# A change to a kernel

A Trainium2 kernel in raw Bass. Each change is traced through the code before it is run; then its result is given, and at the end why.

## The inputs

From the reference program:

~~~python
kernel_name = 'mk_adaln_d2_jaxref_r8_c6f0e7'
~~~

The reference program's inputs, by name, type and shape:

~~~text
L0_attn_x: float32 [1, 2048, 128]
L0_attn_delta: float32 [128, 2, 1]
L0_attn_alpha: float32 [128, 2, 1]
L0_attn_beta: float32 [128, 2, 1]
L0_attn_gamma: float32 [128, 2]
L0_attn_omega: float32 [128]
L0_ffn_norm_w: float32 [128]
L0_ffn_wq: float32 [128, 2048]
L0_ffn_keys: float32 [8, 32, 2, 128]
L0_ffn_expert_down: float32 [1024, 128]
L0_ffn_expert_up: float32 [1024, 128]
L0_c: float32 [1, 128]
L0_wmod: float32 [128, 768]
L1_attn_W_qkv: float32 [128, 384]
L1_attn_b_qkv: float32 [384]
L1_attn_ln_w: float32 [128]
L1_attn_ln_b: float32 [128]
L1_ffn_wqkv: float32 [2, 128, 1536]
L1_ffn_q_scale: float32 [2, 64]
L1_ffn_k_scale: float32 [2, 64]
L1_ffn_wo: float32 [2, 512, 128]
L1_ffn_ln_g: float32 [2, 128]
L1_ffn_ln_b: float32 [2, 128]
L1_ffn_w1: float32 [2, 128, 682]
L1_ffn_b1: float32 [2, 682]
L1_ffn_w2: float32 [2, 341, 128]
L1_ffn_b2: float32 [2, 128]
L1_c: float32 [1, 128]
L1_wmod: float32 [128, 768]
~~~

## The kernel

This version passes the check below. Parts that the changes do not touch are left out, as marked.

~~~python
from contextlib import ExitStack
import numpy as np
import concourse.bass as bass
from concourse import mybir
from concourse.alu_op_type import AluOpType as ALU
ACT = mybir.ActivationFunctionType
AX_X = mybir.AxisListType.X
F32 = mybir.dt.float32
BF16 = mybir.dt.bfloat16
P = 128
T = 2048
D = 128
TILE = 128
NT = T // TILE
CH = 512
NC = T // CH
CT = CH // TILE
EPS = 1e-5
EH, NK, TOPK = 8, 32, 16
NE = NK * NK
# ... lines 21 to 23 left out
LAYERS, H, DH, WIN = 2, 8, 64, 64
# ... lines 25 to 27 left out
HID = D * 4 * 2 // 3
HB = [(0, P), (P, P), (2 * P, HID - 2 * P)]
MASKED = -1e37
LOWEST = -3.0e38
def build(nc, x, delta, alpha, beta, gamma, omega, norm_w, wq, keys, e_down, e_up, c0, wmod0,
          w_qkv, b_qkv, ln_w, ln_b, wqkv, q_scale, k_scale, wo, ln_g, ln_bb, w1, b1, w2, b2,
          c1, wmod1, rotary, out):
    with ExitStack() as ctx:
        def sb(name, shape, dt=F32):
            return ctx.enter_context(nc.sbuf_tensor(name, shape, dt))
        def sem(name):
            return ctx.enter_context(nc.semaphore(name))
        PS = ctx.enter_context(nc.psum_tensor("PS", [P, 8 * CH], F32))
        def bank(b, n=CH):
            return PS[:, b * CH:b * CH + n]
        arena = sb("arena", [P, 9 * NE])
        def carve(start, *shape):
            n = int(np.prod(shape))
            v = arena[:, start:start + n]
            return v.rearrange("p (a b) -> p a b", a=shape[0]) if len(shape) == 2 else v
        x_tok = sb("x_tok", [P, NT, D])
        XT = sb("XT", [P, T])
        HT = sb("HT", [P, T])
        ZA = sb("ZA", [P, 1 + T])
        ZB = sb("ZB", [P, 1 + T])
        ident = sb("ident", [P, P])
        ident_bf = sb("ident_bf", [P, P], BF16)
        center = sb("center", [P, P])
        mean = sb("mean", [P, P])
        cols = sb("cols", [P, 64])
        mod_raw = sb("mod_raw", [P, 12])
        mod = sb("mod", [P, 12])
# ... lines 60 to 63 left out
        eps_c = sb("eps_c", [P, 1])
# ... lines 65 to 69 left out
        wqT = flat[:, 2 * EH * D:4 * EH * D].rearrange("p (a b) -> p a b", a=2 * EH)
        keysT = carve(6 * NE + 4 * D, 4 * P)
        fold = sb("fold", [P, 2 * EH * NK])
# ... lines 73 to 79 left out
        w1_s = sb("w1_s", [P, LAYERS, 2 * HID])
        w2_s = sb("w2_s", [P, LAYERS, 3, D])
        b1_s = sb("b1_s", [P, LAYERS, 6])
# ... lines 83 to 87 left out
        sq_s = sb("sq_s", [P, 2, CH])
        rstd = sb("rstd", [P, 2, CH])
        nrm = sb("nrm", [P, 2, CH])
        h2 = sb("h2", [P, 2, CH])
        START = 8
# ... lines 93 to 102 left out
        CD, CA, CB, CG, CO, CN, CBQ, CBK, CLW, CLB, CC = 0, 2, 4, 6, 8, 9, 10, 11, 12, 13, 14
        CLG, CLBB, CB2 = 16, 18, 20
# ... lines 105 to 136 left out
        mod_ready, mod_done, sig_ready, silc_ready = count("mod_ready mod_done sig_ready silc_ready")
        xT_ps, xT_done, tr_ps, tr_done = count("xT_ps xT_done tr_ps tr_done")
        fold_ps, fold_done, rot_ready = count("fold_ps fold_done rot_ready")
        cen_ready, sq_ready, var_ready, ln_ready = count("cen_ready sq_ready var_ready ln_ready")
        rstd_ready, nrm_ready, aff_ready = count("rstd_ready nrm_ready aff_ready")
        y_ready, silu_ready, x1_done = count("y_ready silu_ready x1_done")
        h2sq_ready, ms_ready, rmsln_ready, rms_ready, xn_done = count("h2sq_ready ms_ready rmsln_ready rms_ready xn_done")
# ... lines 144 to 147 left out
        score_ps, score_ready, ctx_ps, ctx_done, x3_done = count("score_ps score_ready ctx_ps ctx_done x3_done")
# ... lines 149 to 152 left out
        pT_ps, pT_ready, pTo_ready, pTw_ready, pv_ps, pn_ready = count("pT_ps pT_ready pTo_ready pTw_ready pv_ps pn_ready")
        kw_ready, v0_ready, vw_ready, oT_ready, wo_ps, zb_done = count("kw_ready v0_ready vw_ready oT_ready wo_ps zb_done")
        zs_ready, up_ps, gate_ready, hh_ready, down_ps, za_done = count("zs_ready up_ps gate_ready hh_ready down_ps za_done")
# ... lines 156 to 161 stand in the diff
        srt = sb("srt", [P, 2 * EH, TOPK])
        cand = sb("cand", [P, EH, CAND])
# ... lines 164 to 166 left out
        sums = carve(0, 4, NE)
# ... lines 168 to 194 left out
        zs = carve(3 * NE, 2, CH)
        gate = carve(0, 3, CH)
        hh = carve(3 * CH, 3, CH)
        fin = carve(4 * NE, 2, CH)
        def turns(eng, base, ahead, step):
            looped = (NT - ahead) // 2
            with eng.Fori(0, looped) as p:
                for u in range(2):
# ... lines 203 to 211 stand in the diff
            return buf[rows, bass.ds(off, n)]
        def place(h):
            return (h % 2) * (H // 2) + h // 2
        def scores_of(h):
            o = (place(h) // 2) * CH + (place(h) % 2) * KEYS
            return PS[:, o:o + KEYS]
# ... lines 218 to 221 left out
        def _(sp):
# ... lines 223 to 235 left out
            for l in range(LAYERS):
                sp.dma_start(wo_s[:, l, :, :], wo[l].rearrange("(n p) d -> p n d", p=P)).then_inc(ld_w1, 16)
                sp.dma_start(w2_s[:, l, 0:2, :], w2[l, 0:2 * P, :].rearrange("(n p) d -> p n d", p=P)).then_inc(ld_w1, 16)
                sp.dma_start(w2_s[0:tail, l, 2, :], w2[l, 2 * P:HID, :]).then_inc(ld_w1, 16)
            sp.dma_start(w1_s[:, :, :], w1.rearrange("l p n -> p l n")).then_inc(ld_w1, 16)
            for dst, src in small[EARLY:]:
                sp.dma_start(dst, src, allow_slow_non_contiguous=True).then_inc(ld_late, 16)
# ... lines 243 to 246 left out
            sp.wait_ge(stored, 16 * NC)
# ... lines 248 to 250 left out
        def _(pool):
# ... lines 252 to 310 left out
            for l in range(LAYERS):
# ... lines 312 to 331 left out
                def keep_window(t, u):
# ... lines 333 to 336 left out
                    nc.gpsimd.tensor_copy(kT[DH:P, 1 - u, :, 0:WIN], kT[DH:P, u, :, TILE:KEYS]).then_inc(kw_ready, 1)
# ... lines 338 to 366 left out
        def _(act):
            A = nc.scalar
            for dst, src in small[0:EARLY]:
                act.dma_start(dst, src, allow_slow_non_contiguous=True).then_inc(ld_early, 16)
            for c in range(NC):
                act.wait_ge(xT_ps, START + c + 1)
                A.copy(XT[:, c * CH:(c + 1) * CH], bank(c)).then_inc(xT_done, 1)
            act.wait_ge(ld_early, N_EARLY)
            A.activation(silc[:, :], cols[:, CC:CC + 2], ACT.Silu).then_inc(silc_ready, 1)
            A.activation(sig[:, :], cols[:, CD:CD + 4], ACT.Sigmoid).then_inc(sig_ready, 1)
# ... lines 377 to 426 stand in the diff
                A.copy(xn[:, u, :], cols_at(HT, off, TILE)).then_inc(xn_ready, 1)
            def copy_sim(t, u):
                act.wait_ge(sim_ps, t + (START + 1))
                act.wait_ge(kept_ready, t * EH + (START - EH))
                A.copy(sims[:, u, :], bank(u)).then_inc(sim_ready, 1)
            def gelu(t, u):
                act.wait_ge(hid_ps, t + (START + 1))
                act.wait_ge(hidw_ready, t + (START - 1))
                A.activation(gelu_s[:, u, :], PS[:, 2 * CH:4 * CH], ACT.Gelu).then_inc(gelu_ready, 1)
            A.copy(xn[:, 0, :], HT[:, 0:TILE]).then_inc(xn_ready, 1)
            act.wait_ge(sim_ps, START + 1)
            A.copy(sims[:, 0, :], bank(0)).then_inc(sim_ready, 1)
            A.copy(xn[:, 1, :], HT[:, TILE:2 * TILE]).then_inc(xn_ready, 1)
            gelu(0, 0)
            def peer(t, u, off, left):
                if left >= 1:
                    copy_sim(t + 1, 1 - u)
                if left >= 2:
                    copy_xn(t + 2, u, off + 2 * TILE)
                if left >= 1:
# ... lines 447 to 453 stand in the diff
                A.copy(hc[:, u, :], cols_at(HT, off, TILE)).then_inc(hc_ready, 1)
            def bias_qk(t, u):
                act.wait_ge(qkv_ps, t + (START + 1))
                act.wait_ge(score_ps, t + START)
                A.activation(q1[:, u, :], bank(u)[:, 0:TILE], ACT.Identity, bias=cols[:, CBQ:CBQ + 1])
                A.activation(k1[:, u, :], bank(u)[:, TILE:2 * TILE], ACT.Identity,
                             bias=cols[:, CBK:CBK + 1]).then_inc(qk_ready, 1)
            act.wait_ge(aff_ready, START + 3 * NC)
            A.copy(hc[:, 0, :], HT[:, 0:TILE]).then_inc(hc_ready, 1)
            A.copy(hc[:, 1, :], HT[:, TILE:2 * TILE]).then_inc(hc_ready, 1)
            bias_qk(0, 0)
            def band_attend(t, u, off, left):
                if left >= 1:
                    bias_qk(t + 1, 1 - u)
                if left >= 2:
                    copy_hc(t + 2, u, off + 2 * TILE)
                act.wait_ge(ctx_ps, t + (START + 1))
# ... lines 471 to 479 stand in the diff
                def shifted(t, u, off):
                    act.wait_ge(v2_ps, t + (START - 1))
                    plain(act)
                    A.copy(hc[0:DH, u, :], cols_at(ZA, off + 1, TILE, slice(0, DH)))
                    A.copy(hc[DH:P, u, :], cols_at(ZA, off, TILE, slice(DH, P))).then_inc(hs_ready, 1)
                def squares(t):
                    act.wait_ge(qk2_ps, t + (START + 1))
                    act.wait_ge(sssum_ready, t + START)
                    A.activation(sq2[:, INNER:2 * INNER], bank(5), ACT.Square).then_inc(sqk_ready, 1)
                    act.wait_ge(rot0_ready, t + (START + 1))
                    A.activation(sq2[:, 0:INNER], bank(4), ACT.Square).then_inc(sq2_ready, 1)
                def copy_v(t, u):
                    act.wait_ge(v2_ps, t + (START + 1))
                    act.wait_ge(vw_ready, t + (START - 1))
                    A.copy(v2[:, u, :], bank(7)).then_inc(v2_ready, 1)
                def inv_norms(t):
                    act.wait_ge(ss_ready, t + (START + 1))
                    A.activation(lnss[:, :], ss[:, :], ACT.Ln).then_inc(lnss_ready, 1)
# ... lines 498 to 500 left out
                    A.activation(rr[:, :], lnss[:, :], ACT.Exp, scale=-0.5).then_inc(r_ready, 1)
                def copy_kT(t, u):
                    act.wait_ge(qkT_ps, t + (START + 1))
                    A.copy(kT[:, u, :, WIN:KEYS], bank(5).rearrange("p (a b) -> p a b", a=H // 2)).then_inc(kT_ready, 1)
                def exps(t, j):
                    act.wait_ge(max_ready, 2 * t + (START + j + 1))
                    for h in range(j, H, 2):
                        ins = A.activation(pr[:, h // 2, j * KEYS:(j + 1) * KEYS], scores_of(h), ACT.Exp, scale=QK_SCALE,
                                           bias=nmx[:, place(h):place(h) + 1], accum_out=rsum[:, place(h):place(h) + 1])
                    ins.then_inc(p_ready, 1)
                def copy_pT(t):
                    act.wait_ge(pT_ps, 3 * t + (START + 1))
                    A.copy(pT[:, 0:H // 2, :], bank(0).rearrange("p (a b) -> p a b", b=TILE)).then_inc(pT_ready, 1)
                    act.wait_ge(pT_ps, 3 * t + (START + 3))
                    A.copy(pTw[:, :, :], bank(2).rearrange("p (a b) -> p a b", b=TILE)).then_inc(pTw_ready, 1)
                def copy_oT(t):
                    act.wait_ge(pv_ps, t + (START + 1))
                    A.copy(oT[:, :, :], bank(6).rearrange("p (a b) -> p a b", a=INNER // P)).then_inc(oT_ready, 1)
# ... lines 519 to 529 left out
                def attend(t, u, off, left):
# ... lines 531 to 540 left out
                        copy_v(t + 1, 1 - u)
                    if left >= 2:
                        inv_norms(t + 2)
# ... lines 544 to 557 stand in the diff
                act.wait_ge(finT_ps, START + c + 1)
                A.copy(x_tok[:, c * CT:(c + 1) * CT, :], bank(c % 2).rearrange("p (a b) -> p a b", a=CT)).then_inc(fin_out, 1)
        @block.tensor
        def _(pe):
            def mm(o, w, m, start=True, stop=True):
                return nc.tensor.matmul(o, w, m, start=start, stop=stop)
            def add(o, w, m, start=False):
# ... lines 565 to 567 left out
            for c in range(NC):
                for j in range(CT):
                    ins = nc.tensor.transpose(bank(c)[:, j * TILE:(j + 1) * TILE], x_tok[:, c * CT + j, :], ident[:, :])
                ins.then_inc(xT_ps, 1)
            pe.wait_ge(ld_mod, 32)
            pe.wait_ge(silc_ready, START + 1)
            for l in range(2):
                for j in range(6):
# ... lines 576 to 615 stand in the diff
                pe.wait_ge(sim_ready, t + (START - 1))
                mm(bank(u), xn[:, u, :], fold[:, :]).then_inc(sim_ps, 1)
            def hidden(t, u):
                pe.wait_ge(gelu_ready, t + START)
                for e in range(EB):
                    ins = mm(PS[:, 2 * CH + e * P:2 * CH + (e + 1) * P], downT[:, e * P:(e + 1) * P], xn[:, u, :])
# ... lines 622 to 643 left out
            def peer(t, u, off, left):
# ... lines 645 to 647 left out
                if left >= 1:
                    weights(t + 1)
                if left >= 2:
# ... lines 651 to 657 stand in the diff
                pe.wait_ge(hc_ready, t + (START + 1))
                pe.wait_ge(qk_ready, t + (START - 1))
                pe.wait_ge(v_ready, t + (START - 1))
                mm(bank(u)[:, 0:TILE], wqkv1_s[:, 0:D], hc[:, u, :])
                mm(bank(u)[:, TILE:2 * TILE], wqkv1_s[:, D:2 * D], hc[:, u, :])
                mm(bank(6 + u, TILE), hc[:, u, :], wqkv1_s[:, 2 * D:3 * D]).then_inc(qkv_ps, 1)
            def scores(t, u):
# ... lines 665 to 667 left out
                mm(bank(2 + u)[:, TILE:TILE + SPAN], k1[:, 1 - u, :], q1[:, u, 0:SPAN]).then_inc(score_ps, 1)
            def context(t, u):
# ... lines 670 to 674 left out
                add(o[:, 0:SPAN], v1[:, 1 - u, :], sc[:, u, TILE:TILE + SPAN]).then_inc(ctx_ps, 1)
            qkv(0, 0)
            scores(0, 0)
            def band_attend(t, u, off, left):
                if left >= 1:
                    qkv(t + 1, 1 - u)
                context(t, u)
                if left >= 1:
# ... lines 683 to 690 stand in the diff
                base = NT * l
                def project_qk(t, u):
                    pe.wait_ge(hs_ready, t + (START + 1))
                    pe.wait_ge(qT_ready, t + START)
                    mm(bank(4), hc[:, u, :], wqkv_s[:, l, 0:INNER]).then_inc(q2_ps, 1)
                    pe.wait_ge(kT_ready, t + START)
                    mm(bank(5), hc[:, u, :], wqkv_s[:, l, INNER:2 * INNER]).then_inc(qk2_ps, 1)
                def project_v(t, u):
                    pe.wait_ge(v2_ready, t + START)
                    mm(bank(7), hc[:, u, :], wqkv_s[:, l, 2 * INNER:3 * INNER]).then_inc(v2_ps, 1)
# ... lines 701 to 762 left out
                def attend(t, u, off, left):
# ... lines 764 to 771 left out
                    weigh_v(t, u)
                    if left >= 1:
# ... lines 774 to 795 stand in the diff
                pe.wait_ge(fin_out, START + c - 1)
                for j in range(CT):
                    ins = nc.tensor.transpose(bank(c % 2)[:, j * TILE:(j + 1) * TILE], fin[:, c % 2, j * TILE:(j + 1) * TILE], ident[:, :])
                ins.then_inc(finT_ps, 1)
        @block.vector
        def _(dve):
# ... lines 802 to 815 left out
            for op, s, b in ((ALU.mult, 1, ALU.max), (ALU.mult, 0, None)):
                for l in range(2):
                    for j in (2, 5):
# ... lines 819 to 821 left out
                        else:
                            ins = V.tensor_tensor(mod[:, o:o + 1], mod[:, o:o + 1], sgn[:, o:o + 1], op)
                step(ins)
            V.tensor_copy(sgn[:, 0:1], mod[:, 0:1]).then_inc(mod_done, 1)
            dve.wait_ge(sig_ready, START + 1)
            dve.wait_ge(const_ready, 1)
            step(V.tensor_tensor(ema[:, 0:2], sig[:, 0:2], sig[:, 2:4], ALU.mult))
            V.tensor_tensor(ema[:, 2:4], sig[:, 0:2], cols[:, CB:CB + 2], ALU.mult)
# ... lines 830 to 841 stand in the diff
                h = HT[:, c * CH:(c + 1) * CH]
                dve.wait_ge(silu_ready, START + c - 1)
                dve.wait_ge(y_ready, START + c)
                V.tensor_tensor_scan(scan1[:, :], ema[:, 0:1].to_broadcast([P, CH]), h, ema[:, 6:7], ALU.mult, ALU.add)
                V.tensor_tensor_scan(scan2[:, :], ema[:, 1:2].to_broadcast([P, CH]), h, ema[:, 7:8], ALU.mult, ALU.add)
                step(V.tensor_scalar(ysum[:, u, :], h, cols[:, CO:CO + 1], None, ALU.mult))
                V.tensor_copy(ema[:, 6:7], scan1[:, CH - 1:CH])
                V.tensor_copy(ema[:, 7:8], scan2[:, CH - 1:CH])
                step(V.scalar_tensor_tensor(out=ysum[:, u, :], in0=scan1[:, :], scalar=ema[:, 2:3], in1=ysum[:, u, :],
                                            op0=ALU.mult, op1=ALU.add))
                V.scalar_tensor_tensor(out=ysum[:, u, :], in0=scan2[:, :], scalar=ema[:, 3:4], in1=ysum[:, u, :],
                                       op0=ALU.mult, op1=ALU.add).then_inc(y_ready, 1)
            def ema_out(c):
                dve.wait_ge(silu_ready, START + c + 1)
                xt = XT[:, c * CH:(c + 1) * CH]
# ... lines 857 to 873 stand in the diff
                dve.wait_ge(weightT_ps, t + (START + 1))
                dve.wait_ge(gelu_ready, t + (START + 1))
                dve.wait_ge(eout_ps, t + START)
                V.tensor_tensor(hidw[:, :], PS[:, 4 * CH:6 * CH], gelu_s[:, u, :], ALU.mult).then_inc(hidw_ready, 1)
            def residual(t, u, off):
                dve.wait_ge(eout_ps, t + (START + 1))
                xt = cols_at(XT, off, TILE)
                V.scalar_tensor_tensor(out=xt, in0=bank(6 + u, TILE), scalar=mod[:, 5:6], in1=xt,
                                       op0=ALU.mult, op1=ALU.add).then_inc(x2_done, 1)
            def peer(t, u, off, left, first=False):
# ... lines 884 to 936 left out
                for h in range(EH):
                    dve.wait_ge(sum_ready, t * EH + (START + h + 1))
                    dve.wait_ge(kept_used, t * EH + (START + h + 1 - EH))
                    V.scalar_tensor_tensor(out=kept[h], in0=sums[:, h % 4, :], scalar=thr[:, h:h + 1],
                                           in1=sums[:, h % 4, :], op0=ALU.is_ge, op1=ALU.mult).then_inc(kept_ready, 1)
                if not first:
                    residual(t - 1, 1 - u, off - TILE)
            peer(0, 0, 0, NT, first=True)
            peer(1, 1, TILE, NT)
            with dve.Fori(1, NT // 2) as p:
                for u in range(2):
                    peer(2 * p + u, u, (2 * p + u) * TILE, NT)
# ... lines 949 to 955 stand in the diff
                dve.wait_ge(qkv_ps, t + (START + 1))
                dve.wait_ge(ctx_ps, t + START)
                V.tensor_tensor(v1[:, u, :], bank(6 + u, TILE), bv_b[:, :], ALU.add).then_inc(v_ready, 1)
            bias_v(0, 0)
            def band_attend(t, u, off, left):
                dve.wait_ge(score_ps, t + (START + 1))
                V.scalar_tensor_tensor(out=sc[:, u, :], in0=bank(2 + u, TILE + SPAN), scalar=1.0 / float(np.sqrt(D * SPAN)),
                                       in1=band[:, :], op0=ALU.mult, op1=ALU.mult).then_inc(score_ready, 1)
# ... lines 964 to 978 stand in the diff
                q4 = PS[:, 4 * CH:6 * CH].rearrange("p (j h d) -> p j h d", j=2, h=H)
                a4 = ra[:, :].rearrange("p (j h d) -> p j h d", j=2, h=H)
                b4 = rb[:, :].rearrange("p (j h d) -> p j h d", j=2, h=H)
                hd = DH // 2
# ... lines 983 to 996 left out
                def add_parts(t):
                    dve.wait_ge(rot1_ready, t + (START + 1))
                    V.tensor_tensor(ra[:, 0:INNER], ra[:, 0:INNER], rb[:, 0:INNER], ALU.add).then_inc(ra_ready, 1)
# ... lines 1000 to 1002 left out
                def sum_squares(t):
                    dve.wait_ge(half_ready, 2 * t + (START + 2))
                    V.tensor_reduce(ss[:, :], sq2[:, :].rearrange("p (g d) -> p g d", d=DH)[:, :, 0:DH // 4], AX_X,
                                    ALU.add).then_inc(sssum_ready, 1)
                def scale_q(t):
# ... lines 1008 to 1010 left out
                    V.tensor_tensor(v, v, rr[:, 0:H].unsqueeze(2).to_broadcast([P, H, DH]), ALU.mult).then_inc(rotq_ready, 1)
# ... lines 1012 to 1034 left out
                def residual(t, off):
                    dve.wait_ge(wo_ps, t + (START + 1))
                    V.tensor_tensor(cols_at(ZB, off + 1, TILE), bank(6, TILE), cols_at(ZA, off + 1, TILE), ALU.add).then_inc(zb_done, 1)
# ... lines 1038 to 1055 left out
                def attend(t, u, off, left):
# ... lines 1057 to 1068 left out
                    if left >= 2:
                        sum_squares(t + 2)
                    if left >= 1:
# ... lines 1072 to 1078 stand in the diff
                        add_parts(t + 2)
                    if left >= 1:
# ... lines 1081 to 1106 stand in the diff
                                       in1=XT[:, c * CH:(c + 1) * CH], op0=ALU.mult, op1=ALU.add).then_inc(fin_ready, 1)
def rotary_tables():
    f = np.float32
    half = np.arange(0, DH, 2, dtype=f)
    inv_freq = (f(1.0) / np.power(f(10000.0), half / f(DH))).astype(f)
# ... lines 1112 to 1116 left out
    scale = np.power(base[None, :], power[:, None]).astype(f)
    scale = np.concatenate([scale, scale], -1)
# ... lines 1119 to 1139 left out
~~~

## The check

Each version is built for the chip and then run in the instruction-level simulator with its race detector on. The run must end, and the outputs must be finite and agree with the reference within bounds. A version can fail by a data race, a semaphore race, a deadlock, NaN or inf, wrong values, a read of memory that it has not written, or a refusal by the build. The simulator fills memory that was never written with NaN and refuses most reads of bytes that still belong to an earlier tile.

## Change 1, to the kernel above

~~~diff
--- before.py
+++ after.py
@@ -156,6 +156,7 @@
         fin_ready, finT_ps, fin_out = count("fin_ready finT_ps fin_out")
         scan1, scan2 = carve(0, CH), carve(CH, CH)
         ysum, silu_s = carve(2 * CH, 2, CH), carve(4 * CH, 2, CH)
+        rms_s = carve(6 * CH, 2, CH)
         xn = sb("xn", [P, 2, TILE])
         sims = sb("sims", [P, 2, 2 * EH * NK])
         rest = sb("rest", [P, 2 * EH, NK])
@@ -203,9 +204,6 @@
                     step(2 * p + (base + u), u, (2 * p + u) * TILE, NT)
             for t in range(2 * looped, NT):
                 step(base + t, t % 2, t * TILE, NT - 1 - t)
-        def chunk_pairs(eng, k, body):
-            with eng.Fori(0, NC // 2) as p:
-                body(2 * p + k * NC, 2 * p)
         def plain(eng):
             eng.sem_inc(passed, 1)
         def cols_at(buf, off, n, rows=slice(0, P)):
@@ -377,50 +375,75 @@
             act.wait_ge(const_ready, 1)
             def exp_and_ln():
                 A.preload_act_table_set("natural_log_exp_and_others")
-            def norm(k, dst, scale, bias, free=None):
-                for u in range(2):
-                    act.wait_ge(cen_ready, k + (START + u + 1))
-                    A.activation(sq_s[:, u, :], bank(u), ACT.Square).then_inc(sq_ready, 1)
-                for u in range(2):
-                    act.wait_ge(var_ready, k + (START + u + 1))
-                    act.wait_ge(nrm_ready, k + (START + u - 1))
-                    A.activation(rstd[:, u, :], bank(2 + u), ACT.Ln, bias=eps_c[:, 0:1]).then_inc(ln_ready, 1)
-                for u in range(2):
-                    act.wait_ge(ln_ready, k + (START + u + 1))
-                    A.activation(rstd[:, u, :], rstd[:, u, :], ACT.Exp, scale=-0.5).then_inc(rstd_ready, 1)
-                for u in range(2):
-                    if free is not None:
-                        act.wait_ge(free[0], free[1] + (START + u - 1))
-                    act.wait_ge(nrm_ready, k + (START + u + 1))
-                    A.activation(dst(u), nrm[:, u, :], ACT.Identity, scale=scale, bias=bias).then_inc(aff_ready, 1)
+            def squares_of(k):
+                for c in k:
+                    act.wait_ge(cen_ready, START + c + 1)
+                    A.activation(sq_s[:, c % 2, :], bank(c % NC), ACT.Square).then_inc(sq_ready, 1)
+            def inv_stds(k):
+                for c in k:
+                    act.wait_ge(var_ready, START + c + 1)
+                    act.wait_ge(nrm_ready, START + c - 1)
+                    A.activation(rstd[:, c % 2, :], bank(4 + c % 2), ACT.Ln, bias=eps_c[:, 0:1]).then_inc(ln_ready, 1)
+                for c in k:
+                    act.wait_ge(ln_ready, START + c + 1)
+                    A.activation(rstd[:, c % 2, :], rstd[:, c % 2, :], ACT.Exp, scale=-0.5).then_inc(rstd_ready, 1)
+            def scaled(k, dst, scale, bias):
+                for c in k:
+                    act.wait_ge(nrm_ready, START + c + 1)
+                    A.activation(dst(c % NC), nrm[:, c % 2, :], ACT.Identity, scale=scale, bias=bias).then_inc(aff_ready, 1)
+            def norm(n, dst, scale, bias, free=None):
+                first, second = range(n * NC, n * NC + 2), range(n * NC + 2, n * NC + 4)
+                squares_of(first)
+                inv_stds(first)
+                squares_of(second)
+                scaled(first, dst, scale, bias)
+                inv_stds(second)
+                if free is not None:
+                    act.wait_ge(*free)
+                scaled(second, dst, scale, bias)
+            def chunk_of(buf, c, shift=0):
+                return buf[:, c * CH + shift:(c + 1) * CH + shift]
             exp_and_ln()
             act.wait_ge(mod_done, START + 1)
-            chunk_pairs(act, 0, lambda k, c: norm(k, lambda u: cols_at(HT, (c + u) * CH, CH), mod[:, 1:2], mod[:, 0:1]))
+            norm(0, lambda c: chunk_of(HT, c), mod[:, 1:2], mod[:, 0:1])
             for g in range(7):
                 act.wait_ge(tr_ps, START + g + 1)
                 dst = (wqT[:, 4 * g:4 * g + 4, :] if g < 4 else
                        (keysT[:, :] if g == 4 else downT[:, (g - 5) * CH:(g - 4) * CH]).rearrange("p (a b) -> p a b", a=4))
-                A.copy(dst, bank(4 + g % 2).rearrange("p (a b) -> p a b", a=4)).then_inc(tr_done, 1)
+                A.copy(dst, bank(6 + g % 2).rearrange("p (a b) -> p a b", a=4)).then_inc(tr_done, 1)
             act.wait_ge(fold_ps, START + 1)
-            A.copy(fold[:, :], bank(6)).then_inc(fold_done, 1)
+            A.copy(fold[:, :], bank(4)).then_inc(fold_done, 1)
             for c in range(NC):
                 act.wait_ge(y_ready, START + c + 1)
                 act.wait_ge(x1_done, START + c - 1)
                 A.activation(silu_s[:, c % 2, :], ysum[:, c % 2, :], ACT.Silu).then_inc(silu_ready, 1)
-            def rms(k, c):
-                norm(k, lambda u: h2[:, u, :], mod[:, 4:5], mod[:, 3:4], (xn_done, c))
-                for u in range(2):
-                    act.wait_ge(aff_ready, k + (START + u + 1))
-                    A.activation(sq_s[:, u, :], h2[:, u, :], ACT.Square).then_inc(h2sq_ready, 1)
-                for u in range(2):
-                    act.wait_ge(ms_ready, c + (START + u + 1))
-                    A.activation(rstd[:, u, :], bank(4 + u), ACT.Ln, bias=eps_c[:, 0:1]).then_inc(rmsln_ready, 1)
-                for u in range(2):
-                    act.wait_ge(rmsln_ready, c + (START + u + 1))
-                    A.activation(rstd[:, u, :], rstd[:, u, :], ACT.Exp, scale=-0.5).then_inc(rms_ready, 1)
-                act.wait_ge(xn_done, c + (START + 2))
+            def h2_squares(pair):
+                for c in pair:
+                    act.wait_ge(aff_ready, START + NC + c + 1)
+                    act.wait_ge(var_ready, START + 2 * NC)
+                    act.wait_ge(ms_ready, START + c - 1)
+                    A.activation(sq_s[:, c % 2, :], h2[:, c % 2, :], ACT.Square).then_inc(h2sq_ready, 1)
+            def inv_rms(pair):
+                for c in pair:
+                    act.wait_ge(ms_ready, START + c + 1)
+                    act.wait_ge(xn_done, START + c - 1)
+                    A.activation(rms_s[:, c % 2, :], bank(6 + c % 2), ACT.Ln, bias=eps_c[:, 0:1]).then_inc(rmsln_ready, 1)
+                for c in pair:
+                    act.wait_ge(rmsln_ready, START + c + 1)
+                    A.activation(rms_s[:, c % 2, :], rms_s[:, c % 2, :], ACT.Exp, scale=-0.5).then_inc(rms_ready, 1)
             exp_and_ln()
-            chunk_pairs(act, 1, rms)
+            squares_of(range(NC, NC + 2))
+            inv_stds(range(NC, NC + 2))
+            squares_of(range(NC + 2, NC + 4))
+            scaled(range(NC, NC + 2), lambda c: h2[:, c % 2, :], mod[:, 4:5], mod[:, 3:4])
+            inv_stds(range(NC + 2, NC + 4))
+            h2_squares(range(2))
+            inv_rms(range(2))
+            act.wait_ge(xn_done, START + 2)
+            scaled(range(NC + 2, NC + 4), lambda c: h2[:, c % 2, :], mod[:, 4:5], mod[:, 3:4])
+            h2_squares(range(2, 4))
+            inv_rms(range(2, 4))
+            act.wait_ge(xn_done, START + NC)
             def copy_xn(t, u, off):
                 act.wait_ge(hid_ps, t + (START - 1))
                 plain(act)
@@ -447,7 +470,7 @@
                     gelu(t + 1, 1 - u)
             turns(act, 0, 2, peer)
             exp_and_ln()
-            chunk_pairs(act, 2, lambda k, c: norm(k, lambda u: cols_at(HT, (c + u) * CH, CH), mod[:, 7:8], mod[:, 6:7]))
+            norm(2, lambda c: chunk_of(HT, c), mod[:, 7:8], mod[:, 6:7])
             def copy_hc(t, u, off):
                 act.wait_ge(qkv_ps, t + (START - 1))
                 plain(act)
@@ -471,9 +494,8 @@
                 plain(act)
                 A.copy(cols_at(HT, off, TILE), bank(4 + u, TILE)).then_inc(ctx_done, 1)
             turns(act, 0, 2, band_attend)
-            chunk_pairs(act, 3, lambda k, c: norm(k, lambda u: h2[:, u, :], cols[:, CLW:CLW + 1], cols[:, CLB:CLB + 1],
-                                                  (x3_done, c)))
-            chunk_pairs(act, 4, lambda k, c: norm(k, lambda u: cols_at(ZA, (c + u) * CH + 1, CH), mod[:, 10:11], mod[:, 9:10]))
+            norm(3, lambda c: h2[:, c % 2, :], cols[:, CLW:CLW + 1], cols[:, CLB:CLB + 1], (x3_done, START + 2))
+            norm(4, lambda c: chunk_of(ZA, c, 1), mod[:, 10:11], mod[:, 9:10])
             for l in range(LAYERS):
                 base = NT * l
                 act.wait_ge(*((za_done, START + NC * l) if l else (aff_ready, START + 5 * NC)))
@@ -544,14 +566,13 @@
                     if left >= 3:
                         shifted(t + 3, 1 - u, off + 3 * TILE)
                 turns(act, base, 3, attend)
-                chunk_pairs(act, 5 + l, lambda k, c: norm(k, lambda u: cols_at(HT, (c + u) * CH, CH),
-                                                          cols[:, CLG + l:CLG + l + 1], cols[:, CLBB + l:CLBB + l + 1]))
-                with act.Fori(NC * l, NC * (l + 1)) as c:
-                    for b, (o, m) in enumerate(HB):
-                        act.wait_ge(up_ps, c * 3 + (START + b + 1))
-                        act.wait_ge(hh_ready, c * 3 + (START + b - 2))
-                        A.activation(gate[0:m, b, :], PS[0:m, (5 + b % 2) * CH:(6 + b % 2) * CH], ACT.Gelu,
-                                     bias=b1_s[0:m, l, 3 + b:4 + b]).then_inc(gate_ready, 1)
+                norm(5 + l, lambda c: chunk_of(HT, c), cols[:, CLG + l:CLG + l + 1], cols[:, CLBB + l:CLBB + l + 1])
+                for i in range(3 * NC):
+                    k, b, m = 3 * NC * l + i, i % 3, HB[i % 3][1]
+                    act.wait_ge(up_ps, START + k + 1)
+                    act.wait_ge(hh_ready, START + k - 2)
+                    A.activation(gate[0:m, b, :], PS[0:m, (6 + i % 2) * CH:(7 + i % 2) * CH], ACT.Gelu,
+                                 bias=b1_s[0:m, l, 3 + b:4 + b]).then_inc(gate_ready, 1)
                 if l < LAYERS - 1:
                     exp_and_ln()
             for c in range(NC):
@@ -576,40 +597,50 @@
                     ins = mm(bank(7)[:, 6 * l + j:6 * l + j + 1], wmod_s[:, l, j * D:(j + 1) * D], silc[:, l:l + 1])
             ins.then_inc(mod_ready, 1)
             pe.wait_ge(xT_done, START + NC)
-            def norm(k, src, ready=None):
-                for u in range(2):
-                    pe.wait_ge(nrm_ready, k + (START + u - 1))
-                    if ready is not None:
-                        pe.wait_ge(ready[0], ready[1] + (START + u + 1))
-                    mm(bank(u), center[:, :], src(u)).then_inc(cen_ready, 1)
-                for u in range(2):
-                    pe.wait_ge(sq_ready, k + (START + u + 1))
-                    mm(bank(2 + u), mean[:, :], sq_s[:, u, :]).then_inc(var_ready, 1)
-            chunk_pairs(pe, 0, lambda k, c: norm(k, lambda u: cols_at(XT, (c + u) * CH, CH)))
+            def norm(n, src, ready=None):
+                pe.wait_ge(nrm_ready, START + n * NC)
+                for pair in range(2):
+                    two = range(2 * pair, 2 * pair + 2)
+                    for c in two:
+                        if ready is not None:
+                            pe.wait_ge(ready[0], ready[1] + START + c + 1)
+                        mm(bank(c), center[:, :], src(c)).then_inc(cen_ready, 1)
+                    if pair == 0:
+                        mean_squares(n, range(0, 2))
+                mean_squares(n, range(2, 4))
+            def mean_squares(n, two):
+                for c in two:
+                    pe.wait_ge(sq_ready, START + n * NC + c + 1)
+                    pe.wait_ge(ln_ready, START + n * NC + c - 1)
+                    mm(bank(4 + c % 2), mean[:, :], sq_s[:, c % 2, :]).then_inc(var_ready, 1)
+            def chunk_of(buf, c):
+                return buf[:, c * CH:(c + 1) * CH]
+            norm(0, lambda c: chunk_of(XT, c))
             pe.wait_ge(ld_w0, N_W0)
+            pe.wait_ge(mod_done, START + 1)
             for g in range(7):
                 if g >= 2:
                     pe.wait_ge(tr_done, START + g - 1)
                 for j in range(4):
                     src = (wq_s[:, (4 * g + j) * D:(4 * g + j + 1) * D] if g < 4 else
                            keys_s[:, j, :] if g == 4 else down_s[:, 4 * (g - 5) + j, :])
-                    ins = nc.tensor.transpose(bank(4 + g % 2)[:, j * P:(j + 1) * P], src, ident[:, :])
+                    ins = nc.tensor.transpose(bank(6 + g % 2)[:, j * P:(j + 1) * P], src, ident[:, :])
                 ins.then_inc(tr_ps, 1)
             pe.wait_ge(tr_done, START + 5)
+            pe.wait_ge(ln_ready, START + NC)
             kv = keysT[:, :].rearrange("p (h k a) -> p h a k", h=EH, a=2)
             for a in range(2):
                 for h in range(EH):
                     o = (a * EH + h) * NK
-                    ins = mm(bank(6)[:, o:o + NK], wqT[:, 2 * h + a, :], kv[:, h, a, :])
+                    ins = mm(bank(4)[:, o:o + NK], wqT[:, 2 * h + a, :], kv[:, h, a, :])
             ins.then_inc(fold_ps, 1)
             pe.wait_ge(tr_done, START + 7)
             pe.wait_ge(x1_done, START + NC)
-            def rms(k, c):
-                norm(k, lambda u: cols_at(XT, (c + u) * CH, CH))
-                for u in range(2):
-                    pe.wait_ge(h2sq_ready, c + (START + u + 1))
-                    mm(bank(4 + u), mean[:, :], sq_s[:, u, :]).then_inc(ms_ready, 1)
-            chunk_pairs(pe, 1, rms)
+            norm(1, lambda c: chunk_of(XT, c))
+            for c in range(NC):
+                pe.wait_ge(h2sq_ready, START + c + 1)
+                pe.wait_ge(rmsln_ready, START + c - 1)
+                mm(bank(6 + c % 2), mean[:, :], sq_s[:, c % 2, :]).then_inc(ms_ready, 1)
             pe.wait_ge(fold_done, START + 1)
             def key_scores(t, u):
                 pe.wait_ge(xn_ready, t + (START + 1))
@@ -651,7 +682,7 @@
                     hidden(t + 2, u)
             turns(pe, 0, 2, peer)
             pe.wait_ge(x2_done, START + NT)
-            chunk_pairs(pe, 2, lambda k, c: norm(k, lambda u: cols_at(XT, (c + u) * CH, CH)))
+            norm(2, lambda c: chunk_of(XT, c))
             pe.wait_ge(ld_w1, N_W1)
             pe.wait_ge(nrm_ready, START + 3 * NC)
             def qkv(t, u):
@@ -683,8 +714,8 @@
                     scores(t + 1, 1 - u)
             turns(pe, 0, 1, band_attend)
             pe.wait_ge(ctx_done, START + NT)
-            chunk_pairs(pe, 3, lambda k, c: norm(k, lambda u: cols_at(HT, (c + u) * CH, CH)))
-            chunk_pairs(pe, 4, lambda k, c: norm(k, lambda u: cols_at(XT, (c + u) * CH, CH), (x3_done, c)))
+            norm(3, lambda c: chunk_of(HT, c))
+            norm(4, lambda c: chunk_of(XT, c), (x3_done, 0))
             pe.wait_ge(aff_ready, START + 5 * NC)
             pe.wait_ge(masks_ready, 1)
             for l in range(LAYERS):
@@ -774,22 +805,28 @@
                         project_v(t + 1, 1 - u)
                     project_o(t)
                 turns(pe, base, 2, attend)
-                chunk_pairs(pe, 5 + l, lambda k, c: norm(k, lambda u: zs[:, u, :], (zs_ready, c + NC * l)))
-                with pe.Fori(NC * l, NC * (l + 1)) as c:
-                    pe.wait_ge(aff_ready, START + (6 + l) * NC)
-                    hn = cols_at(HT, (c - NC * l) * CH, CH)
+                norm(5 + l, lambda c: zs[:, c % 2, :], (zs_ready, NC * l))
+                pe.wait_ge(nrm_ready, START + (6 + l) * NC)
+                pe.wait_ge(ln_ready, START + (6 + l) * NC)
+                def up(i):
+                    c, b = i // 3, i % 3
+                    o, m = HB[b]
+                    pe.wait_ge(aff_ready, START + (5 + l) * NC + c + 1)
+                    pe.wait_ge(hh_ready, START + 3 * NC * l + i - 1)
+                    mm(PS[0:m, (4 + i % 2) * CH:(5 + i % 2) * CH], w1_s[:, l, o:o + m], chunk_of(HT, c))
+                    mm(PS[0:m, (6 + i % 2) * CH:(7 + i % 2) * CH], w1_s[:, l, HID + o:HID + o + m],
+                       chunk_of(HT, c)).then_inc(up_ps, 1)
+                def down(c):
+                    pe.wait_ge(hh_ready, START + 3 * NC * l + 3 * c + 3)
+                    pe.wait_ge(za_done, START + NC * l + c - 1)
                     for b, (o, m) in enumerate(HB):
-                        if b == 0:
-                            pe.wait_ge(hh_ready, c * 3 + START)
-                        elif b == 2:
-                            pe.wait_ge(hh_ready, c * 3 + (START + 1))
-                        mm(PS[0:m, (3 + b % 2) * CH:(4 + b % 2) * CH], w1_s[:, l, o:o + m], hn)
-                        mm(PS[0:m, (5 + b % 2) * CH:(6 + b % 2) * CH], w1_s[:, l, HID + o:HID + o + m], hn).then_inc(up_ps, 1)
-                    pe.wait_ge(hh_ready, c * 3 + (START + 3))
-                    pe.wait_ge(za_done, c + START)
-                    for b, (o, m) in enumerate(HB):
-                        ins = mm(bank(7), w2_s[0:m, l, b, :], hh[0:m, b, :], b == 0, b == 2)
+                        ins = mm(bank(c % 2), w2_s[0:m, l, b, :], hh[0:m, b, :], b == 0, b == 2)
                     ins.then_inc(down_ps, 1)
+                for i in range(3 * NC):
+                    up(i)
+                    if i % 3 == 0 and i:
+                        down(i // 3 - 1)
+                down(NC - 1)
                 pe.wait_ge(za_done, START + NC * (l + 1))
             for c in range(NC):
                 pe.wait_ge(fin_ready, START + c + 1)
@@ -830,12 +867,11 @@
             step(V.tensor_scalar(ema[:, 4:6], cols[:, CG:CG + 2], float(np.sqrt(0.5)), None, ALU.mult))
             V.tensor_scalar(ema[:, 0:2], ema[:, 0:2], -1.0, 1.0, ALU.mult, ALU.add)
             step(V.tensor_tensor(ema[:, 2:4], ema[:, 2:4], ema[:, 4:6], ALU.mult))
-            def norm(k):
-                for u in range(2):
-                    dve.wait_ge(rstd_ready, k + (START + u + 1))
-                    dve.wait_ge(aff_ready, k + (START + u - 1))
-                    V.tensor_tensor(nrm[:, u, :], bank(u), rstd[:, u, :], ALU.mult).then_inc(nrm_ready, 1)
-            chunk_pairs(dve, 0, lambda k, c: norm(k))
+            def norm(n, pair):
+                for c in range(n * NC + 2 * pair, n * NC + 2 * pair + 2):
+                    dve.wait_ge(rstd_ready, START + c + 1)
+                    dve.wait_ge(aff_ready, START + c - 1)
+                    V.tensor_tensor(nrm[:, c % 2, :], bank(c % NC), rstd[:, c % 2, :], ALU.mult).then_inc(nrm_ready, 1)
             def ema_scan(c):
                 u = c % 2
                 dve.wait_ge(aff_ready, START + c + 1)
@@ -857,17 +893,18 @@
                 V.scalar_tensor_tensor(out=xt, in0=silu_s[:, c % 2, :], scalar=mod[:, 2:3], in1=xt,
                                        op0=ALU.mult, op1=ALU.add).then_inc(x1_done, 1)
             for c in range(NC):
+                if c < 2:
+                    norm(0, c)
                 ema_scan(c)
                 if c:
                     ema_out(c - 1)
             ema_out(NC - 1)
-            def rms(k, c):
-                norm(k)
-                for u in range(2):
-                    dve.wait_ge(rms_ready, c + (START + u + 1))
-                    V.scalar_tensor_tensor(out=cols_at(HT, (c + u) * CH, CH), in0=h2[:, u, :], scalar=cols[:, CN:CN + 1],
-                                           in1=rstd[:, u, :], op0=ALU.mult, op1=ALU.mult).then_inc(xn_done, 1)
-            chunk_pairs(dve, 1, rms)
+            norm(1, 0)
+            norm(1, 1)
+            for c in range(NC):
+                dve.wait_ge(rms_ready, START + c + 1)
+                V.scalar_tensor_tensor(out=HT[:, c * CH:(c + 1) * CH], in0=h2[:, c % 2, :], scalar=cols[:, CN:CN + 1],
+                                       in1=rms_s[:, c % 2, :], op0=ALU.mult, op1=ALU.mult).then_inc(xn_done, 1)
             before = n[0]
             PER = 13
             def hidden_weights(t, u):
@@ -949,7 +986,8 @@
             hidden_weights(NT - 1, 1)
             residual(NT - 1, 1, (NT - 1) * TILE)
             n[0] = before + PER * NT
-            chunk_pairs(dve, 2, lambda k, c: norm(k))
+            norm(2, 0)
+            norm(2, 1)
             dve.wait_ge(ld_late, N_LATE)
             dve.wait_ge(masks_ready, 1)
             def bias_v(t, u):
@@ -964,15 +1002,15 @@
                 if left >= 1:
                     bias_v(t + 1, 1 - u)
             turns(dve, 0, 1, band_attend)
-            def norm_out(k, c):
-                norm(k)
-                for u in range(2):
-                    dve.wait_ge(aff_ready, k + (START + u + 1))
-                    xt = cols_at(XT, (c + u) * CH, CH)
-                    V.scalar_tensor_tensor(out=xt, in0=h2[:, u, :], scalar=mod[:, 8:9], in1=xt,
+            for pair in range(2):
+                norm(3, pair)
+                for c in range(2 * pair, 2 * pair + 2):
+                    dve.wait_ge(aff_ready, START + 3 * NC + c + 1)
+                    xt = XT[:, c * CH:(c + 1) * CH]
+                    V.scalar_tensor_tensor(out=xt, in0=h2[:, c % 2, :], scalar=mod[:, 8:9], in1=xt,
                                            op0=ALU.mult, op1=ALU.add).then_inc(x3_done, 1)
-            chunk_pairs(dve, 3, norm_out)
-            chunk_pairs(dve, 4, lambda k, c: norm(k))
+            norm(4, 0)
+            norm(4, 1)
             for l in range(LAYERS):
                 base = NT * l
                 dve.wait_ge(rot_ready, START + l + 1)
@@ -1072,7 +1110,6 @@
                         normalise(t + 1, 0)
                     if left >= 2:
                         guard_squares(t + 2)
-                    residual(t, off)
                     if left >= 1:
                         inverses(t + 1, 1)
                     if left >= 2:
@@ -1081,26 +1118,30 @@
                         normalise(t + 1, 1)
                     if left >= 2:
                         scale_q(t + 2)
+                    residual(t, off)
                 turns(dve, base, 2, attend)
-                def shift(k, c):
-                    for u in range(2):
-                        off = (c + u) * CH
-                        dve.wait_ge(cen_ready, k + (START + u - 1))
-                        V.tensor_copy(zs[0:DH, u, :], cols_at(ZB, off + 1, CH, slice(0, DH)))
-                        V.tensor_copy(zs[DH:P, u, :], cols_at(ZB, off, CH, slice(DH, P))).then_inc(zs_ready, 1)
-                    norm(k)
-                chunk_pairs(dve, 5 + l, shift)
-                with dve.Fori(NC * l, NC * (l + 1)) as c:
-                    off = (c - NC * l) * CH
-                    dve.wait_ge(down_ps, c + START)
-                    for b, (o, m) in enumerate(HB):
-                        dve.wait_ge(gate_ready, c * 3 + (START + b + 1))
-                        V.scalar_tensor_tensor(out=hh[0:m, b, :], in0=PS[0:m, (3 + b % 2) * CH:(4 + b % 2) * CH],
-                                               scalar=b1_s[0:m, l, b:b + 1], in1=gate[0:m, b, :],
-                                               op0=ALU.add, op1=ALU.mult).then_inc(hh_ready, 1)
-                    dve.wait_ge(down_ps, c + (START + 1))
-                    V.scalar_tensor_tensor(out=cols_at(ZA, off + 1, CH), in0=bank(7), scalar=cols[:, CB2 + l:CB2 + l + 1],
-                                           in1=cols_at(ZB, off + 1, CH), op0=ALU.add, op1=ALU.add).then_inc(za_done, 1)
+                for c in range(NC):
+                    dve.wait_ge(cen_ready, START + (5 + l) * NC + c - 1)
+                    V.tensor_copy(zs[0:DH, c % 2, :], ZB[0:DH, c * CH + 1:(c + 1) * CH + 1])
+                    V.tensor_copy(zs[DH:P, c % 2, :], ZB[DH:P, c * CH:(c + 1) * CH]).then_inc(zs_ready, 1)
+                norm(5 + l, 0)
+                norm(5 + l, 1)
+                def add_down(c):
+                    dve.wait_ge(down_ps, START + NC * l + c + 1)
+                    V.scalar_tensor_tensor(out=ZA[:, c * CH + 1:(c + 1) * CH + 1], in0=bank(c % 2),
+                                           scalar=cols[:, CB2 + l:CB2 + l + 1], in1=ZB[:, c * CH + 1:(c + 1) * CH + 1],
+                                           op0=ALU.add, op1=ALU.add).then_inc(za_done, 1)
+                for i in range(3 * NC):
+                    k, b, m = 3 * NC * l + i, i % 3, HB[i % 3][1]
+                    if b == 0:
+                        dve.wait_ge(down_ps, START + NC * l + i // 3)
+                    dve.wait_ge(gate_ready, START + k + 1)
+                    V.scalar_tensor_tensor(out=hh[0:m, b, :], in0=PS[0:m, (4 + i % 2) * CH:(5 + i % 2) * CH],
+                                           scalar=b1_s[0:m, l, b:b + 1], in1=gate[0:m, b, :],
+                                           op0=ALU.add, op1=ALU.mult).then_inc(hh_ready, 1)
+                    if b == 0 and i:
+                        add_down(i // 3 - 1)
+                add_down(NC - 1)
             for c in range(NC):
                 dve.wait_ge(finT_ps, START + c - 1)
                 V.scalar_tensor_tensor(out=fin[:, c % 2, :], in0=ZA[:, c * CH + 1:(c + 1) * CH + 1], scalar=mod[:, 11:12],
~~~

### Trace

1. Hunks in order.
 - New arena view `rms_s = carve(6 * CH, 2, CH)`, columns 3072 to 4095; `chunk_pairs` is removed.
 - ACT: `norm` is rebuilt as `squares_of`, `inv_stds` and `scaled`. Centre banks are 0-3, variance banks 4/5, transposes 6/7, fold bank 4. The rms part uses `rms_s` and banks 6/7.
 - ACT: norms 2 to 6 and the gate loop are unrolled, with gate banks 6/7.
 - PE: norm, transposes, fold, rms, `up` (4/5 and 6/7) and `down` (0/1).
 - DVE: norm and ema interleaved, rms, x3, `residual` moved to the end of `attend`, zs, hh and `add_down`.

2. Norm n in general. PE waits `nrm_ready` START+4n, so all earlier nrm reads of banks 0-3 are over. It centres c0 and c1, then runs mean c0 and c1 with `ln_ready, START + n*NC + c - 1`. For n=1, c=0 the count is START+3, so Ln of chunks 0-2 is done. Among the `Ln` reads, the last reader of bank 4 was chunk 2, so this is exact for them. For c=2 it is START+5, so chunk 4 was read. The banks are safe.

3. `sq_s`: ACT writes slot 0 for c2 after `inv_stds(first)` waited for `var_ready` of both first chunks, so PE has read it. The next norm's c0 comes after `inv_stds(second)`. Closed.

4. `rstd` and `nrm`: Ln of c waits `nrm_ready` START+c-1, so nrm c-2 is done. DVE nrm c waits `aff_ready` START+c-1, so the affine of c-2 is done. Is there a cycle? ACT runs scaled(first) before inv_stds(second). DVE nrm 2 needs rstd 2 and affine 0, and Ln 2 needs nrm 0. All progress.

5. Start-up: mod lies in bank 7, and g=1 now transposes into bank 7. The new `pe.wait_ge(mod_done, START + 1)` stands before the loop, and `mod_done` comes at the end of DVE's mod work. Fold writes bank 4, last read by Ln chunk 2; `pe.wait_ge(ln_ready, START + NC)` covers it. Norm 1 then rewrites bank 4. Has ACT copied fold out? PE waits `x1_done` START+4, which needs the silus, queued behind the fold copy on ACT. The Trainium skill calls the ScalarE queue strict FIFO but states no completion order from that. A second path exists: mean c=4 waits `sq_ready` START+5, again a later ACT instruction. The kernel's own `bias_qk` signals q1 only through the later k1 increment, so this form of ordering is in use in the passing code. Some residue remains, but it is small.

6. DVE ema interleave: norm(0,0), scan 0, norm(0,1), scan 1, ema_out(0). ema_out(0) waits silu 1, which is queued on ACT after norm 0. ACT's norm 0 needs nrm 2 and 3, issued by DVE before ema_out(0). scan 2 waits silu 1, and that also arrives. XT is overwritten by ema_out only after silu, hence after affine 3 and every centre matmul. The carries `ema[:, 6:8]` keep their `step`. No cycle.

7. Rms phase. ACT order: sq 4,5; Ln/Exp 4,5; sq 6,7; scaled 4,5; Ln/Exp 6,7; h2 squares 0,1; inv_rms 0,1; wait `xn_done` START+2; scaled 6,7; h2 squares 2,3; inv_rms 2,3. DVE: nrm 4,5; nrm 6,7 (needs affine 4 and 5); xn 0,1. Nothing in xn 0,1 needs scaled 6,7, so the wait is met. h2 squares wait `var_ready` START+8 before reusing `sq_s`. PE ms c=2 waits `rmsln_ready` START+1. Ln into `rms_s` for c=2 waits `xn_done` START+1. Banks 6/7 are free of transposes through `tr_done` START+7.

8. Does `rms_s` trample anything? It lies after `silu_s` (2048-3071) and before 4096, inside `sums` (0-4095), so nothing needed across the peer phase can live there. The layout of `flat` is left out. If wq_s or wqT overlaps, both were last read before `fold_ps`, which ACT awaited. keysT is at 6656. The first `sums` write follows scores, which follow `xn_done` START+4. No printed conflict.

9. Peer entry: sims banks 0/1, hidden 2/3, weights 4/5, eout 6/7. `xn_ready` comes after ACT's `xn_done` START+4 wait, which follows all nrm reads and all Ln reads. Norm 2 starts after `x2_done` START+16, the end of the chain that read those banks. Context banks 4/5 of the band phase follow `hc_ready`, queued after `aff_ready` START+12 and all Ln reads.

10. Norm 3: ACT waits `(x3_done, START + 2)` before affines 14,15. DVE issues nrm 12,13, x3 0,1 (needing affines 12,13), then nrm 14,15. Affines 12,13 precede the wait on ACT. Ln 14 needs nrm 12 only. Good. Norm 4's centre c waits `x3_done` START+c+1 and reads XT just updated.

11. Moved `residual(t, off)`. It frees bank 6 through `zb_done`. Could inverses(t+1,1), add_parts(t+2), normalise(t+1,1) or scale_q(t+2) need something held behind `zb_done` t? scale_q needs `rr`, from ACT inv_norms(t+2), behind copy_v(t+1); PE issues project_v(t+1) before project_o(t). sum_squares(t+2), already ahead of the old residual, shows project_qk(t+2) is issued earlier. Normalise of half 1 needs the odd exps of t+1 in banks 2/3. The PE lines for scores, and the wait on `zb_done`, are left out. The printed lines give no cycle: the next weigh_v belongs to PE attend(t+1).

12. zs: the DVE copy for c=2 waits `cen_ready` START+21 for l=0, met by centre 0. Centres 0,1 and means 0,1 need only zs 0,1 and ACT. All four zs copies before nrm are therefore reachable. The attention readers of banks 0-5 precede the last wo, whose residual precedes zs.

13. FFN: up(i) waits hh i-2, so banks 4/5 and 6/7 (gate precedes hh) are free. PE runs up 0,1,2,3, down 0, up 4, 5, 6, down 1. At i=3 DVE waits `down_ps` 1; down 0 needs hh 0-2, and up(3) needs hh count 2. Met. At i=4, up waits hh count 3, already awaited by down 0. Last: up 9, down 2, up 10, 11, down 3. down 2 needs `za_done` 1, from add_down(0) at i=3; down 3 needs 2, from add_down(1) at i=6. Gate slot b waits hh k-3. Banks 0/1 are covered by `nrm_ready` START+(6+l)*4, bank 4/5 by `ln_ready`. HID=341, so m=85 is legal at start partition 0.

14. Layer end and tail: PE waits `za_done` START+4(l+1). DVE fin 0 and 1 read ZA chunks 0 and 1, whose completion down 3's `za_done` wait has covered through `down_ps`. fin 2 and 3 wait on finT, after PE's full `za_done` wait. Apart from SP's `START` increments and `passed`, each semaphore keeps one incrementing engine.

15. Weighing: no printed line gives a race, cycle or stale read. The riskiest new access is PE's variance write to bank 4 after the fold copy, closed by `pe.wait_ge(x1_done, START + NC)` through the later silus. The moved residual rests partly on lines left out. The forecast is a pass.

Verdict before the run: it passes the check (chance of passing: 86 in 100).

### Result

The version passed the check.

## Why change 1 passed

A near version failed with a data race:

~~~text
PsumBankConflict: PSUM bank conflict (core 0): Activation READ(PS) and the earlier PE WRITE(PS) both use PSUM bank 4, partitions 0-31, and nothing orders them: the earlier instruction is PE instruction #39 and engine Activation is only synchronized with PE instructions through #35.
Prior Instruction I-1770 :  PE Matmult out=[dt.float32@PS_set+2304:[[4096, 128], [1, 128]]] in=[dt.float32@ident_set:[[128, 128], [1, 128]], dt.float32@rotL_set+256:[[4096, 128], [1, 128]]] start_tensor_calc=True stop_tensor_calc=True is_transpose=True tile_size=(128, 128) tile_position=(0, 0) 
[cut]
~~~

From that version to this one:

~~~diff
--- before.py
+++ after.py
@@ -411,7 +411,7 @@
                 dst = (wqT[:, 4 * g:4 * g + 4, :] if g < 4 else
                        (keysT[:, :] if g == 4 else downT[:, (g - 5) * CH:(g - 4) * CH]).rearrange("p (a b) -> p a b", a=4))
-                A.copy(dst, bank(4 + g % 2).rearrange("p (a b) -> p a b", a=4)).then_inc(tr_done, 1)
+                A.copy(dst, bank(6 + g % 2).rearrange("p (a b) -> p a b", a=4)).then_inc(tr_done, 1)
             act.wait_ge(fold_ps, START + 1)
-            A.copy(fold[:, :], bank(6)).then_inc(fold_done, 1)
+            A.copy(fold[:, :], bank(4)).then_inc(fold_done, 1)
             for c in range(NC):
                 act.wait_ge(y_ready, START + c + 1)
@@ -618,4 +618,5 @@
             norm(0, lambda c: chunk_of(XT, c))
             pe.wait_ge(ld_w0, N_W0)
+            pe.wait_ge(mod_done, START + 1)
             for g in range(7):
                 if g >= 2:
@@ -624,12 +625,13 @@
                     src = (wq_s[:, (4 * g + j) * D:(4 * g + j + 1) * D] if g < 4 else
                            keys_s[:, j, :] if g == 4 else down_s[:, 4 * (g - 5) + j, :])
-                    ins = nc.tensor.transpose(bank(4 + g % 2)[:, j * P:(j + 1) * P], src, ident[:, :])
+                    ins = nc.tensor.transpose(bank(6 + g % 2)[:, j * P:(j + 1) * P], src, ident[:, :])
                 ins.then_inc(tr_ps, 1)
             pe.wait_ge(tr_done, START + 5)
+            pe.wait_ge(ln_ready, START + NC)
             kv = keysT[:, :].rearrange("p (h k a) -> p h a k", h=EH, a=2)
             for a in range(2):
                 for h in range(EH):
                     o = (a * EH + h) * NK
-                    ins = mm(bank(6)[:, o:o + NK], wqT[:, 2 * h + a, :], kv[:, h, a, :])
+                    ins = mm(bank(4)[:, o:o + NK], wqT[:, 2 * h + a, :], kv[:, h, a, :])
             ins.then_inc(fold_ps, 1)
             pe.wait_ge(tr_done, START + 7)
~~~

The easiest place to break is the set-up after norm 0. The variance matmuls now write `bank(4 + c % 2)`, and PE may start the weight transposes while ACT still has the `Ln` of chunks 2 and 3 to do. Before `for g in range(7)`, PE has no wait on `ln_ready` for those chunks.

The near version kept `bank(4 + g % 2)` there. Its message names a PE transpose at `PS_set+2304`, which is bank 4 (2048) plus 256, with source offset 256: g=0, j=2. By count, PE instructions are 16 transposes, 12 mod matmuls, then 8 for norm 0. #35 is then the mean of chunk 2 and #39 is this transpose, so the Activation read is likely the `Ln` of chunk 2.

Here `bank(6 + g % 2)` shares no bank with the variances. Two consequences are covered. Bank 7 held the mod results, so `pe.wait_ge(mod_done, START + 1)` comes first. Bank 6 is used by g=6, so the fold moves to bank 4 behind `pe.wait_ge(ln_ready, START + NC)`.

The deciding rule is in the message: two engines in one bank and quadrant must be ordered. The Trainium skill's PSUM page says the same of the chip, where the collision is a hardware error; neither version was run there.

The trace in hindsight. The forecast was right. Step 5 found both added waits, `mod_done` for bank 7 and `ln_ready` for the fold in bank 4. It never asked what the near run shows to be the main risk, the g=0 transposes beside the `Ln` read of bank 4; step 1 only lists the separate banks. Step 15 named a different riskiest access, the variance write after the fold copy.



Step 8 leaned on the left-out layout of `flat`, and step 11 on left-out PE lines for scores and `zb_done`. The result settles both for the simulator, as it does the residue left in step 5 about the fold copy; nothing is settled for the chip.

To carry over. When a change moves one phase's PSUM banks, list the next phase's first writes to those banks and find the wait that puts each after the last read by another engine. If that phase is moved too, repeat the check for the banks it now takes.
